# A change to a kernel

A Trainium2 kernel in raw Bass. Each change is traced through the code before it is run; then its result is given, and at the end why.

## The inputs

From the reference program:

~~~python
kernel_name = 'mk_gps_d2_gnn_r8_052da7'
~~~

The reference program's inputs, by name, type and shape:

~~~text
x: float32 [6250, 256]
src: int32 [200000]
dst: int32 [200000]
edge_type_8: int32 [200000]
L0_gnn_Wp: float32 [256, 256]
L0_gnn_a_src: float32 [1, 8, 32]
L0_gnn_a_trg: float32 [1, 8, 32]
L0_gnn_Wskip: float32 [256, 256]
L0_gnn_bias: float32 [256]
L0_mix_Wq: float32 [256, 256]
L0_mix_Wk: float32 [256, 256]
L0_mix_Wv: float32 [256, 256]
L0_mix_Wm: float32 [256, 256]
L0_mix_W1: float32 [512, 512]
L0_mix_W2: float32 [512, 256]
L0_mix_g1: float32 [256]
L0_mix_b1: float32 [256]
L0_mix_g2: float32 [256]
L0_mix_b2: float32 [256]
L0_ffn_W_fx: float32 [256, 512]
L0_ffn_b_fx: float32 [512]
L0_ffn_W_x: float32 [256, 512]
L0_ffn_b_x: float32 [512]
L0_ffn_W_slice: float32 [64, 64]
L0_ffn_b_slice: float32 [64]
L0_ffn_W_q: float32 [64, 64]
L0_ffn_W_k: float32 [64, 64]
L0_ffn_W_v: float32 [64, 64]
L0_ffn_W_out: float32 [512, 256]
L0_ffn_b_out: float32 [256]
L0_ffn_temperature: float32 [1, 8, 1, 1]
L1_gnn_weight: float32 [8, 256, 256]
L1_gnn_bias: float32 [256]
L1_mix_Wqkv: float32 [768, 256]
L1_mix_bqkv: float32 [768]
L1_mix_Wproj: float32 [256, 256]
L1_mix_bproj: float32 [256]
L1_mix_temperature: float32 [1, 8, 1, 1]
L1_ffn_gate_w: float32 [256, 8]
L1_ffn_gate_b: float32 [8]
L1_ffn_W1: float32 [8, 256, 512]
L1_ffn_b1: float32 [8, 512]
L1_ffn_W2: float32 [8, 512, 256]
L1_ffn_b2: float32 [8, 256]
~~~

## The kernel

This version passes the check below. Parts that the changes do not touch are left out, as marked.

~~~python
import struct
from contextlib import ExitStack
import concourse.bass as bass
from concourse import mybir
ALU = mybir.AluOpType
ACT = mybir.ActivationFunctionType
AX = mybir.AxisListType
F32 = mybir.dt.float32
BF16 = mybir.dt.bfloat16
I32 = mybir.dt.int32
I16 = mybir.dt.int16
RMAX = bass.bass_isa.ReduceOp.max
N, C, E = 6250, 256, 200000
P = 125
NT = N // P
H, D = 8, 32
EC = E // P
LANES = 128
CH = (E + NT * (LANES - 1)) // LANES
G = 13
# ... lines 21 to 52 left out
def constants(nc, m):
    sb = m.sb
    m.ident = sb("ident", [128, 128], F32)
    m.ones = sb("ones", [128, 128], F32)
# ... lines 57 to 59 left out
    with m.block() as block:
        @block.gpsimd
        def _(pool):
            pool.memset(m.ident[:, :], 0.0).then_inc(m.s_const, 1)
            pool.memset(m.ones[:, :], 1.0).then_inc(m.s_const, 1)
            pool.memset(m.ones3[:, :], 1.0)
            pool.iota(m.count_p[:, :], [[1, P]], base=0, channel_multiplier=0,
                      allow_small_or_imprecise_dtypes=True)
            pool.wait_ge(m.s_const, 2)
            pool.affine_select(out=m.ident[:, :], in_=m.ident[:, :], compare_op=ALU.not_equal, fill=1.0,
                               base=0, pattern=[[-1, 128]], channel_multiplier=1)
# ... lines 71 to 124 left out
def sort_constants(nc, m, hold):
    m.spare_no = hold("spare_no", [128, NT, 2], I32)
    m.spare_node = hold("spare_node", [128, NT, 2], I32)
    p_i = hold("p_i", [128, 1], I32)
    bit = hold("bit", [128, 8], I32)
    sign = hold("sign", [128, 8], F32)
    s_iota = m.sem("s_sort_iota")
    with m.block() as block:
        @block.gpsimd
        def _(pool):
            pool.iota(p_i[:, :], [[0, 1]], base=0, channel_multiplier=1).then_inc(s_iota, 1)
            pool.iota(m.spare_no[:, :, :], [[0, NT], [128, 2]], base=0, channel_multiplier=1).then_inc(s_iota, 1)
            pool.iota(m.spare_node[:, :, :], [[128, NT], [0, 2]], base=NOBODY, channel_multiplier=0).then_inc(s_iota, 1)
# ... lines 138 to 155 left out
def sorts_and_rows(nc, m, a, row_i, node_f):
    with ExitStack() as ctx:
        sb, ps, sem = m.scope(nc, ctx)
        bits = lambda x: x.bitcast(I32)
# ... lines 160 to 167 left out
        s_fill, s_node_t, s_src = sem("se_s_fill"), sem("se_s_node_t"), sem("se_s_src")
# ... lines 169 to 190 left out
        key_a, key_b, key_c, tile_i = (pb(x, [P, EC], I32) for x in ("key_a", "key_b", "key_c", "tile_i"))
# ... lines 192 to 196 left out
        need = pb("need", [128, NT], I32)
        live = pb("live", [128, NT, 2], I32)
        spare = pb("spare", [128, NT, 2], I32)
        prep.close()
        early = ExitStack()
        eb = lambda name, shape: early.enter_context(nc.sbuf_tensor(name, shape, F32))
        prod = eb("prod", [128, 2, 2, C])
        xn = [eb(f"xn{u}", [P, C]) for u in range(2)]
# ... lines 205 to 247 left out
        with m.block() as block:
            @block.sync
            def _(sp):
                def sort_work():
                    sp.dma_start(key_a[:, :], a["src"].rearrange("(p j) -> p j", p=P)).then_inc(s_load, 16)
                    sp.dma_start(key_b[:, :], a["dst"].rearrange("(p j) -> p j", p=P)).then_inc(s_load, 16)
                    sp.dma_start(key_c[:, :], a["edge_type_8"].rearrange("(p j) -> p j", p=P)).then_inc(s_load, 16)
                    sp.dma_start(w_ps[:, :, 0:C], a["L0_gnn_Wp"].rearrange("(c p) n -> p c n", p=128)).then_inc(s_wp, 16)
                    sp.dma_start(w_ps[:, :, C:2 * C], a["L0_gnn_Wskip"].rearrange("(c p) n -> p c n", p=128)).then_inc(s_wp, 16)
                    sp.dma_start(w_kv[:, :, 0:C], a["L0_mix_Wk"].rearrange("(c p) n -> p c n", p=128)).then_inc(s_wp, 16)
                    sp.dma_start(w_kv[:, :, C:2 * C], a["L0_mix_Wv"].rearrange("(c p) n -> p c n", p=128)).then_inc(s_wp, 16)
                    sp.dma_start(a_row[:, 0, :], a["L0_gnn_a_src"].rearrange("a h f -> a (h f)").broadcast_to((128, C))).then_inc(s_wp, 16)
                    sp.dma_start(a_row[:, 1, :], a["L0_gnn_a_trg"].rearrange("a h f -> a (h f)").broadcast_to((128, C))).then_inc(s_wp, 16)
                    sp.dma_start(skip_b[:, :], a["L0_gnn_bias"].rearrange("(o c) -> o c", o=1)).then_inc(s_wp, 16)
                    sp.dma_start(w_q[:, :, :], a["L0_mix_Wq"].rearrange("(c p) n -> p c n", p=128)).then_inc(s_wq, 16)
                    sp.dma_start(w_m[:, :, :], a["L0_mix_Wm"].rearrange("(c p) n -> p c n", p=128)).then_inc(s_wq, 16)
                    sp.wait_ge(s_prep, 1)
                    sp.dma_start(key_c[:, :], a["dst"].rearrange("(p j) -> p j", p=P)).then_inc(s_load, 16)
                    sp.dma_start(key_b[:, :], a["src"].rearrange("(p j) -> p j", p=P)).then_inc(s_load, 16)
                    sp.dma_start(m.x[:, :, :], a["x"].rearrange("(t p) c -> p t c", p=P)).then_inc(s_x, 16)
                    for k in range(2 * COUNTED):
# ... lines 269 to 275 stand in the diff
                def row_work():
                    sp.wait_ge(s_zero, 3)
                    sp.dma_start(m.table0[N:N + 1, :], pad_row[:, :]).then_inc(s_pad, 16)
                    sp.dma_start(w1[:, :, :], a["L0_mix_W1"].rearrange("(c p) n -> p c n", p=128)).then_inc(s_w1, 16)
                    sp.dma_start(w2[:, :, :], a["L0_mix_W2"].rearrange("(c p) n -> p c n", p=128)).then_inc(s_w1, 16)
                    for c in range(2):
                        sp.dma_start(gb[:, 0, c:c + 1], a["L0_mix_g1"][128 * c:128 * c + 128].rearrange("(p o) -> p o", o=1)).then_inc(s_w1, 16)
                        sp.dma_start(gb[:, 1, c:c + 1], a["L0_mix_b1"][128 * c:128 * c + 128].rearrange("(p o) -> p o", o=1)).then_inc(s_w1, 16)
                    sp.dma_start(gb2[:, 0, :], a["L0_mix_g2"].rearrange("(o c) -> o c", o=1).broadcast_to((P, C))).then_inc(s_w1, 16)
                    sp.dma_start(gb2[:, 1, :], a["L0_mix_b2"].rearrange("(o c) -> o c", o=1).broadcast_to((P, C))).then_inc(s_w1, 16)
                    for k in range(6):
                        yield
                    for n in range(NT):
                        yield
                        sp.wait_ge(s_act, n + 1)
                        sp.wait_ge(s_sc, n + 1)
                        sp.dma_start(m.table0[n * P:n * P + P, :], row[n % 2][:, :]).then_inc(s_out[n % 2], 16)
                        sp.dma_start(m.skip_rows[n * P:n * P + P, :], skip[n % 2][:, :]).then_inc(s_out[n % 2], 16)
                        yield
                    yield
                    sp.wait_ge(s_out[0], 16 * NT)
                    sp.wait_ge(s_out[1], 16 * NT)
                    sp.wait_ge(s_pad, 16)
                    yield
                weave(plan, sort=sort_work(), rows=row_work())
                sp.wait_ge(s_node_t, 1)
                sp.dma_start(m.node_t.rearrange("(p e) -> p e", p=128), keys[0][:, FS // 2:FS].bitcast(BF16)).then_inc(s_fill, 16)
                sp.wait_ge(s_kept, 16)
                sp.wait_ge(s_fill, 32)
            @block.vector
            def _(dve):
                def sort_work():
                    dve.memset(pick[:, :, :], 0.0)
                    dve.drain()
                    dve.memset(pick[:, :, :].rearrange("p a b -> p (a b)")[:, 0:NT * NT:NT + 1], 1.0)
                    for s in range(2):
                        key, packed, shift, null_row = ((key_a, [key_b, key_c], 16, 0), (key_c, [key_b], 13, N))[s]
                        x = keys[2 * s]
                        dve.memset(x[:, :], struct.unpack("f", struct.pack("I", KEY_BIT | (NOWHERE << shift) | null_row))[0])
                        if s == 0:
                            dve.memset(row_i[:, CH:CH + G], 0)
                        dve.wait_ge(s_load, 48 + 32 * s)
                        dve.tensor_scalar(tile_i[:, :], key[:, :], -float(P // 2), 1.0 / P, ALU.add, ALU.mult)
                        dve.drain()
                        dve.tensor_copy(tile16[:, :], tile_i[:, :])
                        dve.scalar_tensor_tensor(out=key[:, :], in0=tile_i[:, :], scalar=float(128 - P), in1=key[:, :],
                                                 op0=ALU.mult, op1=ALU.add)
                        yield
                        if s == 0:
                            dve.scalar_tensor_tensor(out=packed[0][:, :], in0=packed[0][:, :], scalar=float(R),
# ... lines 326 to 341 left out
                        dve.tensor_scalar(wide[:, :], m.ones[0:NT, 0:128], count[:, 0:1], None, ALU.mult).then_inc(s_wide, 1)
# ... lines 343 to 348 left out
                        dve.tensor_scalar(need[:, :], need[:, :], LANES - 1, None, ALU.bitwise_and)
                        dve.drain()
                        dve.tensor_scalar(need[:, :], need[:, :], -1.0, float(LANES), ALU.mult, ALU.add)
                        dve.drain()
                        dve.tensor_scalar(need[:, :], need[:, :], LANES - 1, None, ALU.bitwise_and)
                        dve.drain()
                        dve.tensor_tensor(live[:, :, :], m.spare_no[:, :, :],
                                          need[:, :].unsqueeze(2).broadcast_to((128, NT, 2)), ALU.is_lt)
# ... lines 357 to 367 left out
                    for s in range(1):
# ... lines 369 to 444 left out
                        for h in range(2):
                            dve.tensor_scalar(bits(low), bits(buf[at][:, half * h:half * h + half]), shift, LANES - 1,
# ... lines 447 to 458 left out
                        dve.tensor_scalar(bits(buf[at][:, 0:CH]), bits(k[:, 0:CH]), shift, LANES - 1,
# ... lines 460 to 473 left out
                def row_work():
# ... lines 475 to 542 left out
                    for slot in range(-LEAD, SPAN * PAIRS + TAIL):
# ... lines 544 to 548 left out
                        if i is not None:
# ... lines 550 to 556 left out
                            for j, p_m in enumerate((p_a, p_kv)):
                                for g in range(2):
                                    ins = dve.tensor_tensor(
                                        mn[:, j, 128 * g:128 * g + 128].rearrange("p (h v) -> p h v", h=4),
                                        p_m[0:P, 132 * g:132 * g + 128].rearrange("p (h v) -> p h v", h=4),
                                        z[:, j, g, :].unsqueeze(2).broadcast_to((P, 4, 32)), ALU.mult)
# ... lines 563 to 576 left out
                        if i is not None:
# ... lines 578 to 580 left out
                            dve.tensor_tensor(hn[:, :, :], hn[:, :, :], gb2[:, 0, :].unsqueeze(1).broadcast_to((P, 2, C)),
                                              ALU.mult)
                            dve.tensor_tensor(m.x[:, 2 * i:2 * i + 2, :], m.x[:, 2 * i:2 * i + 2, :],
                                              gb2[:, 1, :].unsqueeze(1).broadcast_to((P, 2, C)), ALU.add)
# ... lines 585 to 602 left out
            def _(act):
# ... lines 604 to 627 left out
                def row_work():
# ... lines 629 to 635 left out
                    act.activation(xn[0][:, :], m.x[:, 0, :], ACT.Identity, scale=m.rstd[:, 0:1], bias=m.nmr[:, 0:1]
                                   ).then_inc(s_xn, 1)
                    yield
                    for n in range(NT):
# ... lines 640 to 642 left out
                        if n + 1 < NT:
                            act.activation(xn[1 - u][:, :], m.x[:, n + 1, :], ACT.Identity, scale=m.rstd[:, n + 1:n + 2],
# ... lines 645 to 722 left out
            def _(pe):
# ... lines 724 to 766 left out
                def row_work():
# ... lines 768 to 780 left out
                    for n in range(NT):
# ... lines 782 to 784 left out
                        for c in range(2):
                            mm = pe.transpose(p_t[:, c * P:c * P + P], xn[n % 2][:, c * 128:c * 128 + 128], m.ident[0:P, 0:P])
# ... lines 787 to 801 left out
                        pe.matmul(p_a[0:P, C:2 * C], m.ones[0:1, 0:P], skip_b[:, :], start=False, stop=False)
# ... lines 803 to 928 left out
def score_bounds(nc, m, acc, smax):
    with ExitStack() as ctx:
        sb, ps, sem = m.scope(nc, ctx)
# ... lines 932 to 936 left out
        with m.block() as block:
            @block.vector
            def _(dve):
# ... lines 940 to 952 left out
                dve.tensor_tensor(bound, m.score[:, :, H:2 * H], top[:, :].unsqueeze(1).broadcast_to((P, NT, H)), ALU.add)
# ... lines 954 to 973 left out
def attend(nc, m, row_i, node_f, acc, smax):
    with ExitStack() as ctx:
        sb, ps, sem = m.scope(nc, ctx)
# ... lines 977 to 997 left out
        with m.block() as block:
            @block.gpsimd
            def _(pool):
                pool.iota(minus_p[:, :], [[0, 1]], base=0, channel_multiplier=-1,
                          allow_small_or_imprecise_dtypes=True).then_inc(s_p, 1)
                for n in range(NG):
                    for q, gs in parts:
                        if n >= 3:
                            pool.wait_ge(s_agg, (n - 3) * G + gs[-1] + 1)
                        for g in gs:
                            pool.indirect_dma_start(out=rows[n % 3][:, g, :], out_offset=None, in_=m.table0,
                                                    in_offset=bass.IndirectOffsetOnAxis(ap=row_i[:, n * G + g:n * G + g + 1],
# ... lines 1010 to 1023 left out
            def _(act):
# ... lines 1025 to 1027 left out
                def one_hot_turned(n):
# ... lines 1029 to 1031 left out
                    act.activation(hot_t[:, :, :].rearrange("p g e -> p (g e)"), wide[n % 2][:, :], ACT.Relu, bias=m.ones[0:P, 0:1],
# ... lines 1033 to 1055 left out
            def _(dve):
                def one_hot(n, v, gs):
                    k = len(gs)
                    dve.tensor_tensor(hot[v][:, gs[0]:gs[0] + k, :], m.count_p[:, :].unsqueeze(1).broadcast_to((128, k, P)),
                                      node_f[:, bass.ds(n * G + gs[0], k)].unsqueeze(2).broadcast_to((128, k, P)),
# ... lines 1061 to 1088 left out
                def step(n, w, lap):
# ... lines 1090 to 1107 left out
                    def scale_rows(q):
                        gs = parts[q][1]
                        part = rows[v][:, gs[0]:gs[-1] + 1, :]
                        dve.tensor_tensor(part[:, :, 0:C].rearrange("p g (h f) -> p g h f", h=H),
                                          part[:, :, 0:C].rearrange("p g (h f) -> p g h f", h=H),
                                          part[:, :, C:TW].unsqueeze(3).broadcast_to((128, len(gs), H, D)),
# ... lines 1114 to 1162 left out
        sb, ps, sem = m.scope(nc, ctx)
# ... lines 1164 to 1184 left out
def attention_add(nc, m, a, acc, z):
    with ExitStack() as ctx:
        sb, ps, sem = m.scope(nc, ctx)
# ... lines 1188 to 1192 left out
        with m.block() as block:
# ... lines 1194 to 1205 left out
            def _(dve):
                for n in range(NT + 2):
# ... lines 1208 to 1213 left out
                    if n < NT:
                        dve.tensor_tensor(y[u][:, :].rearrange("p (h f) -> p h f", h=H),
                                          acc[:, n, 0:C].rearrange("p (h f) -> p h f", h=H),
                                          z[:, n, :].unsqueeze(2).broadcast_to((P, H, D)), ALU.mult)
# ... lines 1218 to 1231 left out
def slice_logits_weights(nc, m, a, w_log, b_log):
    with ExitStack() as ctx:
        sb, ps, sem = m.scope(nc, ctx)
# ... lines 1235 to 1248 left out
        with m.block() as block:
# ... lines 1250 to 1259 left out
            def _(dve):
# ... lines 1261 to 1265 left out
                dve.tensor_copy(b_x[:, :, :], b_x1[:, :].unsqueeze(2).broadcast_to((128, 4, 3)))
# ... lines 1267 to 1271 left out
                for c in range(2):
                    dve.tensor_tensor(w_log[:, c, :].rearrange("p (h g) -> p h g", h=H),
                                      p_w[c][:, :].rearrange("p (h g) -> p h g", h=H),
                                      temp[:, :].unsqueeze(2).broadcast_to((128, H, SL)), ALU.mult)
                b = b_all[:, :].rearrange("p (h g) -> p h g", h=H)
                dve.tensor_tensor(b, p_b[0:3, :].rearrange("p (h g) -> p h g", h=H),
                                  b_s[:, :].unsqueeze(1).broadcast_to((3, H, SL)), ALU.add)
                dve.drain()
                dve.tensor_tensor(b, b, temp[0:3, :].unsqueeze(2).broadcast_to((3, H, SL)), ALU.mult)
# ... lines 1281 to 1297 left out
def slice_weights(nc, m, w_log, b_log, swt, sx):
    with ExitStack() as ctx:
        sb, ps, sem = m.scope(nc, ctx)
        xn = [sb(f"sl_xn{u}", [P, C + 1], F32) for u in range(2)]
# ... lines 1302 to 1312 left out
        with m.block() as block:
            @block.scalar
            def _(act):
                act.wait_ge(s_zero, 1)
                def front(n, u):
                    if later(n):
                        act.wait_ge(s_sum, n - 1)
                    act.activation(xn[u][:, 0:C], m.x[:, n, :], ACT.Identity, scale=m.rstd[:, bass.ds(n, 1)],
# ... lines 1321 to 1333 left out
            def _(dve):
                for u in range(2):
                    dve.memset(xn[u][:, C:C + 1], 1.0)
                dve.memset(zero[:, :], 0.0)
                dve.drain().then_inc(s_zero, 1)
                def step(n, u):
# ... lines 1340 to 1346 left out
                    dve.tensor_tensor(e, l, top[:, :].unsqueeze(2).broadcast_to((P, H, SL)), ALU.subtract).then_inc(s_sub, 1)
# ... lines 1348 to 1352 left out
                    dve.tensor_tensor(e, e, total[:, :].unsqueeze(2).broadcast_to((P, H, SL)), ALU.mult).then_inc(s_sw, 1)
# ... lines 1354 to 1358 left out
            def _(pe):
# ... lines 1360 to 1362 left out
                def front(n, u):
# ... lines 1364 to 1366 left out
                    for c in range(2):
                        mm = pe.transpose(p_t[:, P * c:P * c + P], xn[u][:, 128 * c:128 * c + 128], m.ident[0:P, 0:P])
# ... lines 1369 to 1376 left out
                def step(n, u, last):
# ... lines 1378 to 1385 left out
                    for o in range(4):
                        mm = pe.matmul(p_s[o][:, 0:C + 1], w[u][:, 128 * o:128 * o + 128], xn[u][:, :],
# ... lines 1388 to 1390 left out
def slice_attention(nc, m, a, sx, w_back):
    with ExitStack() as ctx:
        sb, ps, sem = m.scope(nc, ctx)
# ... lines 1394 to 1407 left out
        wide = lambda x: x.unsqueeze(2).broadcast_to((64, H, 64))
        with m.block() as block:
# ... lines 1410 to 1418 left out
            def _(pe):
# ... lines 1420 to 1433 left out
                for h in range(H):
                    mm = pe.matmul(b[4][0:64, h:h + 1], norm[0:1, 64 * h:64 * h + 64], m.ones[0:1, 0:1], start=True, stop=True)
# ... lines 1436 to 1513 left out
        sb, ps, sem = m.scope(nc, ctx)
# ... lines 1515 to 1554 left out
def relation_table(nc, m, w, row_i, node_f):
    with ExitStack() as ctx:
        sb, ps, sem = m.scope(nc, ctx)
        bits = lambda x: x.bitcast(I32)
        Q = FS // 4
        xn = [sb(f"rt_xn{u}", [P, C], F32) for u in range(2)]
# ... lines 1561 to 1572 left out
        with m.block() as block:
# ... lines 1574 to 1583 left out
            def _(act):
                def norm(n):
                    if n >= 2:
                        act.wait_ge(s_tr, n - 1)
                    act.activation(xn[n % 2][:, :], m.x[:, n, :], ACT.Identity, scale=m.rstd[:, n:n + 1],
# ... lines 1589 to 1630 left out
            def _(dve):
                def sort_work():
# ... lines 1633 to 1674 left out
                    dve.tensor_scalar(bits(lane[:, 0:CH]), bits(k[:, 0:CH]), 16, LANES - 1,
# ... lines 1676 to 1685 left out
            def _(pe):
                def turn(n):
# ... lines 1688 to 1690 left out
                    for c in range(2):
                        mm = pe.transpose(p_t[n % 2][:, P * c:P * c + P], xn[n % 2][:, 128 * c:128 * c + 128], m.ident[0:P, 0:P])
# ... lines 1693 to 1761 left out
def relational_mix(nc, m, a, row_i, node_f, acc):
    with ExitStack() as ctx:
        sb, ps, sem = m.scope(nc, ctx)
# ... lines 1765 to 1772 left out
        xn = sb("mo_xn", [P, C], F32)
        xt = sb("mo_xt", [128, 2, P], F32)
        sq = xn
# ... lines 1776 to 1813 left out
        with nc.Block() as block:
            @block.gpsimd
            def _(pool):
                for i in range(CH // 2):
                    if i >= RING:
                        pool.wait_ge(s_agg, i - RING + 1)
                    for j in range(2):
                        pool.indirect_dma_start(out=rows[:, i % RING, j, :], out_offset=None, in_=m.table1,
                                                in_offset=bass.IndirectOffsetOnAxis(ap=row_i[:, 2 * i + j:2 * i + j + 1], axis=0)
# ... lines 1823 to 1836 left out
            def _(act):
                def row_work():
                    for f in MIX_FRAMES:
                        k, q = f + 1, f - QUAD_AT + 2
                        n, e = f - QUAD_AT, f - QUAD_AT - 1
                        for t in range(SLOTS):
                            if k < NT:
                                if t == 1:
# ... lines 1845 to 1847 left out
                                    act.activation(xn[:, :], m.x[:, k, :], ACT.Identity, scale=m.rstd[:, k:k + 1],
# ... lines 1849 to 1867 left out
                            if 0 <= q < NT:
                                if t == 2:
# ... lines 1870 to 1875 left out
                                    act.activation(xn[:, :], m.x[:, q, :], ACT.Identity, scale=m.rstd[:, q:q + 1],
# ... lines 1877 to 1899 left out
            def _(dve):
# ... lines 1901 to 1910 left out
                def unit_rows(at, u, rows_at, s_read):
                    full = at.unsqueeze(2).broadcast_to((P, H, D))
                    half = at.unsqueeze(2).broadcast_to((P, H, D // 2))
# ... lines 1914 to 1923 left out
                def row_work():
                    for f in MIX_FRAMES:
                        k, i, q = f + 1, f - QUAD_AT + 1, f - QUAD_AT + 2
                        e = f - QUAD_AT - 1
                        for t in range(SLOTS):
# ... lines 1929 to 1972 left out
                            if 0 <= e < NT and t == 1:
# ... lines 1974 to 1979 left out
                                dve.tensor_tensor(heads(y[:, :]), v[:, :, 1:HB], z[:, :].unsqueeze(2).broadcast_to((P, H, D)),
# ... lines 1981 to 2003 left out
                def one_hot(n):
                    dve.tensor_tensor(hot[n % 2][:, :, :], m.count_p[:, :].unsqueeze(1).broadcast_to((128, HOTS, P)),
                                      node_f[:, n * HOTS:n * HOTS + HOTS].unsqueeze(2).broadcast_to((128, HOTS, P)),
# ... lines 2007 to 2030 left out
                dve.tensor_copy(acc[:, :, :], y[:, :].unsqueeze(1).broadcast_to((P, NT, C)))
# ... lines 2032 to 2037 left out
            def _(pe):
# ... lines 2039 to 2042 left out
                def fold_rest(n, g, what):
                    u = n % 2
                    half = v1[u][:, 4 * g:4 * g + 4, :].rearrange("p h v -> p (h v)")
                    if what == 2:
                        return add(p_one(g), m.ones[0:P, 0:3], half)
# ... lines 2048 to 2067 left out
                def row_work():
                    for f in MIX_FRAMES:
                        k, q = f + 1, f - QUAD_AT + 2
                        o, n, e = f - 1, f - QUAD_AT, f - QUAD_AT - 1
                        for t in range(SLOTS):
                            if k < NT:
                                if t == 7:
# ... lines 2075 to 2077 left out
                                    for c in range(2):
                                        mm = pe.transpose(p_t[:, P * c:P * c + P], xn[:, 128 * c:128 * c + 128], m.ident[0:P, 0:P])
# ... lines 2080 to 2105 left out
                            if 0 <= q < NT:
                                if t == 9:
# ... lines 2108 to 2112 left out
                                    for c in range(2):
                                        mm = pe.transpose(p_t[:, P * c:P * c + P], xn[:, 128 * c:128 * c + 128], m.ident[0:P, 0:P])
# ... lines 2115 to 2189 left out
NE = 8
GT = 10
MC = (2 * N + NE * (LANES - 1)) // LANES
MG = 15
RX, RY, LA = 8, 6, 5
BIAS_AT = RX + RY
HID_AT = BIAS_AT + 2 * NE
BACK_AT = HID_AT + 4
RING_G = (NT - BACK_AT) // 2
def experts(nc, m, a, out):
    with ExitStack() as ctx:
        sb, ps, sem = m.scope(nc, ctx)
        w1 = sb("ex_w1", [128, 2, NE, FH], F32)
        w2 = sb("ex_w2", [128, NE, 4, C], F32)
        b2 = sb("ex_b2", [128, NE, C], F32)
        w_g = sb("ex_w_g", [128, 2, NE], F32)
        b_g = sb("ex_b_g", [P, NE], F32)
        space = sb("ex_space", [128, NT, C], F32)
        xn = space[0:P, :, :]
# ... lines 2209 to 2215 stand in the diff
        col = sb("ex_col", [P, NT], F32)
        over = sb("ex_over", [P, GT, NE, NE], F32)
        same = sb("ex_same", [P, GT, NE, NE], F32)
        before = sb("ex_before", [P, NE, NE], F32)
        tri_f = sb("ex_tri_f", [P, P], F32)
        tri = sb("ex_tri", [P, P], BF16)
        full = sb("ex_full", [P, P], BF16)
        sel = sb("ex_sel", [P, NT, NE], BF16)
        run = [sb(f"ex_run{u}", [P, NT, NE], F32) for u in range(2)]
        pos = sb("ex_pos", [P, NT, NE], F32)
# ... lines 2226 to 2232 stand in the diff
        xtc = [sb(f"ex_xtc{u}", [128, 2, LANES], F32) for u in range(2)]
        ht_both = sb("ex_ht", [128, 2, 4, LANES], F32)
        ht = [ht_both[:, u, :, :] for u in range(2)]
        chunk_ge = ht_both[0:1, :, :, :].rearrange("p u q n -> p (u q n)")[:, 0:MC * NE].rearrange("p (c e) -> p c e", e=NE)
        p_t = [ps(f"ex_p_t{k}", [128, 512]) for k in range(2)]
        p_g = [ps(f"ex_p_g{k}", [128, 512]) for k in range(2)]
        p_h = [ps(f"ex_p_h{k}", [128, 512]) for k in range(2)]
        p_y = [ps(f"ex_p_y{k}", [128, 512]) for k in range(2)]
        p_pre, p_tot = p_h
        p_u = p_g
        s_g, s_w, s_tri, s_xn, s_tr, s_xt, s_gate, s_logit, s_sub, s_exp, s_sel, s_pre, s_place, s_scat = (
            sem("ex_" + x) for x in ("s_g", "s_w", "s_tri", "s_xn", "s_tr", "s_xt", "s_gate", "s_logit", "s_sub", "s_exp",
                                     "s_sel", "s_pre", "s_place", "s_scat"))
        s_b1, s_tc, s_xtc, s_h, s_hid, s_gelu, s_u, s_ht, s_y, s_ys, s_fin, s_out = (sem("ex_" + x) for x in (
            "s_b1", "s_tc", "s_xtc", "s_h", "s_hid", "s_gelu", "s_u", "s_ht", "s_y", "s_ys", "s_fin", "s_out"))
        s_xs = [sem(f"ex_s_xs{r}") for r in range(RX)]
        s_st = [sem(f"ex_s_st{r}") for r in range(RY)]
        s_back = [sem(f"ex_s_back{r}") for r in range(RING_G)]
        pairs = NT // 2
        def experts_of(engine, g):
            return nc.values_load_multi_w_load_instructions(
                chunk_e[0:1, MG * g:MG * g + MG], engines=[engine], min_val=0, max_val=NE - 1,
                skip_runtime_bounds_check_because="the number of an expert is a count from 0, made at most NE - 1")[1]
        with m.block() as block:
            @block.sync
            def _(sp):
                sp.dma_start(w_g[:, :, :], a["L1_ffn_gate_w"].rearrange("(c p) e -> p c e", p=128)).then_inc(s_g, 16)
                sp.dma_start(b_g[:, :], a["L1_ffn_gate_b"].rearrange("(o e) -> o e", o=1).broadcast_to((P, NE))).then_inc(s_g, 16)
                for c in range(2):
                    sp.dma_start(w1[:, c, :, :], a["L1_ffn_W1"][:, 128 * c:128 * c + 128, :].rearrange("e p n -> p e n")).then_inc(s_w, 16)
                for k in range(4):
                    sp.dma_start(w2[:, :, k, :], a["L1_ffn_W2"][:, 128 * k:128 * k + 128, :].rearrange("e p n -> p e n")).then_inc(s_w, 16)
                sp.dma_start(b2[:, :, :], a["L1_ffn_b2"].rearrange("(o e) c -> o e c", o=1).broadcast_to((128, NE, C))).then_inc(s_w, 16)
                sp.wait_ge(s_scat, 32 * NT)
                sp.dma_start(b1, a["L1_ffn_b1"].rearrange("(o e) n -> o e n", o=1).broadcast_to((128, NE, FH))).then_inc(s_b1, 16)
                for c in range(MC + LA):
                    if c < MC:
                        if c >= RX:
                            sp.wait_ge(s_tc, c - RX + 1)
                        sp.dma_start(xs[:, c % RX, :], m.moe_in[LANES * c:LANES * c + LANES, :]).then_inc(s_xs[c % RX], 16)
                    if c >= LA:
                        k = c - LA
                        sp.wait_ge(s_ys, k + 1)
                        sp.dma_start(m.moe_out[LANES * k:LANES * k + LANES, :], ys[:, k % RY, :]).then_inc(s_st[k % RY], 16)
                for k in range(NT // 5):
                    sp.wait_ge(s_fin, 5 * k + 5)
                    sp.dma_start(out.rearrange("(t p) c -> p t c", p=P)[:, 5 * k:5 * k + 5, :],
                                 m.x[:, 5 * k:5 * k + 5, :]).then_inc(s_out, 16)
                sp.wait_ge(s_out, 16 * (NT // 5))
            @block.scalar
            def _(act):
                def exps(g):
                    act.wait_ge(s_sub, g + 1)
                    act.activation(prob[:, GT * g:GT * g + GT, :], prob[:, GT * g:GT * g + GT, :], ACT.Exp).then_inc(s_exp, 1)
                for i in range(pairs):
                    for j in range(2):
                        n = 2 * i + j
                        ins = act.activation(xn[:, n, :], m.x[:, n, :], ACT.Identity, scale=m.rstd[:, n:n + 1],
                                             bias=m.nmr[:, n:n + 1])
                    ins.then_inc(s_xn, 1)
                    if i >= 7 and (i - 7) % 5 == 0:
                        exps((i - 7) // 5)
                exps(NT // GT - 1)
                for c in range(-2, MC - 1):
                    if c + 1 >= 0:
                        act.wait_ge(s_u, c + 2)
                        if c >= 1:
                            act.wait_ge(s_y, c)
                        act.copy(ht[(c + 1) % 2].rearrange("p q n -> p (q n)"), p_u[(c + 1) % 2][:, :]).then_inc(s_ht, 1)
                    if c + 2 < MC:
                        act.wait_ge(s_hid, c + 3)
                        act.activation(hid[c % 2], hid[c % 2], ACT.Gelu).then_inc(s_gelu, 1)
            @block.gpsimd
            def _(pool):
                pool.affine_select(out=before[:, :, :], in_=m.ones[0:P, 0:NE * NE].rearrange("p (e j) -> p e j", e=NE),
                                   compare_op=ALU.is_gt, fill=0.0, base=0, pattern=[[1, NE], [-1, NE]],
# ... lines 2309 to 2320 stand in the diff
                    r = n % RING_G
                    if n >= RING_G:
                        pool.wait_ge(s_fin, n - RING_G + 1)
                    for k in range(2):
                        pool.indirect_dma_start(out=back[:, r, k, :], out_offset=None, in_=m.moe_out,
                                                in_offset=bass.IndirectOffsetOnAxis(ap=place[:, k, n:n + 1], axis=0)
                                                ).then_inc(s_back[r], 16)
            @block.vector
            def _(dve):
                def logits(g):
                    part, c = prob[:, GT * g:GT * g + GT, :], col[:, GT * g:GT * g + GT]
                    dve.wait_ge(s_gate, 5 * g + 5)
                    dve.tensor_tensor(part, p_g[g % 2][0:P, 0:GT * NE].rearrange("p (t e) -> p t e", e=NE),
                                      b_g[:, :].unsqueeze(1).broadcast_to((P, GT, NE)), ALU.add).then_inc(s_logit, 1)
                    dve.drain()
                    dve.tensor_reduce(c, part, AX.X, ALU.max)
                    dve.drain()
                    dve.tensor_tensor(part, part, c.unsqueeze(2).broadcast_to((P, GT, NE)), ALU.subtract).then_inc(s_sub, 1)
                def ranks(g):
                    part, c = prob[:, GT * g:GT * g + GT, :], col[:, GT * g:GT * g + GT]
                    dve.wait_ge(s_exp, g + 1)
                    dve.tensor_reduce(c, part, AX.X, ALU.add)
                    dve.drain()
                    dve.reciprocal(c, c)
                    dve.drain()
                    dve.tensor_tensor(part, part, c.unsqueeze(2).broadcast_to((P, GT, NE)), ALU.mult)
                    dve.drain()
                    own = part.unsqueeze(3).broadcast_to((P, GT, NE, NE))
                    other = part.unsqueeze(2).broadcast_to((P, GT, NE, NE))
                    dve.tensor_tensor(same[:, :, :, :], other, own, ALU.is_equal)
                    dve.tensor_tensor(over[:, :, :, :], other, own, ALU.is_gt)
                    dve.drain()
                    dve.tensor_tensor(same[:, :, :, :], same[:, :, :, :],
                                      before[:, :, :].unsqueeze(1).broadcast_to((P, GT, NE, NE)), ALU.mult)
                    dve.drain()
# ... lines 2356 to 2362 stand in the diff
                for i in range(pairs):
                    dve.wait_ge(s_tr, i + 1)
                    if i >= 2:
                        dve.wait_ge(s_gate, i - 1)
                    dve.tensor_copy(xt[i % 2][:, :, :].rearrange("p c n -> p (c n)"), p_t[i % 2][:, 0:4 * P]).then_inc(s_xt, 1)
                    if i >= 5 and i % 5 == 0:
                        logits(i // 5 - 1)
                    if i >= 7 and (i - 7) % 5 == 0:
                        ranks((i - 7) // 5)
                logits(NT // GT - 1)
                ranks(NT // GT - 1)
                dve.drain()
                dve.tensor_scalar(sel[:, :, :], rank[:, :, :], 2.0, None, ALU.is_lt).then_inc(s_sel, 1)
                dve.wait_ge(s_pre, 1)
                tot = p_tot[0:P, 0:NT * NE].rearrange("p (t e) -> p t e", e=NE)
                dve.tensor_copy(run[0][:, :, :], tot)
                dve.drain()
                at, k = 0, 1
# ... lines 2381 to 2385 left out
                dve.tensor_scalar(num_i[:, :], run[at][:, NT - 1, :], float(LANES - 1), None, ALU.add)
# ... lines 2387 to 2389 left out
                dve.tensor_tensor(pos[:, :, :], pos[:, :, :], p_pre[0:P, 0:NT * NE].rearrange("p (t e) -> p t e", e=NE), ALU.add)
                dve.drain()
                dve.tensor_copy(num[0][:, :], num_i[:, :])
                dve.drain()
                for s, k in enumerate((1, 2, 4)):
                    dve.tensor_tensor(num[(s + 1) % 2][:, k:NE], num[s % 2][:, k:NE], num[s % 2][:, 0:NE - k], ALU.add)
                    dve.tensor_copy(num[(s + 1) % 2][:, 0:k], num[s % 2][:, 0:k])
                    dve.drain()
                dve.tensor_tensor(base[:, :], num[1][:, :], num_i[:, :], ALU.subtract)
                dve.drain()
                dve.scalar_tensor_tensor(out=pos[:, :, :], in0=base[:, :].unsqueeze(1).broadcast_to((P, NT, NE)),
                                         scalar=float(LANES), in1=pos[:, :, :], op0=ALU.mult, op1=ALU.add)
                dve.drain()
                for k in range(2):
                    dve.scalar_tensor_tensor(out=run[k][:, :, :], in0=rank[:, :, :], scalar=float(k), in1=pos[:, :, :],
                                             op0=ALU.is_equal, op1=ALU.mult)
                dve.drain()
# ... lines 2407 to 2413 stand in the diff
                dve.tensor_reduce(chunk_f[:, :], chunk_ge[:, :, :], AX.X, ALU.add)
                dve.drain()
                dve.tensor_scalar(chunk_e[:, :], chunk_f[:, :], float(NE - 1), None, ALU.min).then_inc(s_place, 1)
                for k in range(2):
                    dve.scalar_tensor_tensor(out=run[k][:, :, :], in0=rank[:, :, :], scalar=float(k), in1=prob[:, :, :],
                                             op0=ALU.is_equal, op1=ALU.mult)
                dve.drain()
                for k in range(2):
                    dve.tensor_reduce(cw[:, k, :], run[k][:, :, :], AX.X, ALU.add)
                dve.wait_ge(s_w, 112)
                lists = {}
                def copy_turned(c):
                    dve.wait_ge(s_tc, c + 1)
                    if c >= 2:
                        dve.wait_ge(s_h, c - 1)
                    dve.tensor_copy(xtc[c % 2][:, :, :].rearrange("p c n -> p (c n)"), p_t[c % 2][:, 0:2 * LANES]).then_inc(s_xtc, 1)
                for c in range(-3, MC):
                    if 0 <= c + 2 < MC:
# ... lines 2432 to 2434 left out
                        dve.wait_ge(s_h, k + 1)
                        if k == 0:
                            dve.wait_ge(s_b1, 16)
                        if k >= 2:
                            dve.wait_ge(s_u, k - 1)
                        dve.tensor_tensor(hid[k % 2], p_h[k % 2][:, :],
                                          b1[:, bass.ds(lists[k // MG][k % MG], 1), :].rearrange("p o n -> p (o n)"),
                                          ALU.add).then_inc(s_hid, 1)
                    if c + 3 < MC:
                        copy_turned(c + 3)
                    if c >= 0:
                        dve.wait_ge(s_y, c + 1)
                        if c >= RY:
                            dve.wait_ge(s_st[c % RY], 16 * (c // RY))
                        dve.tensor_tensor(ys[:, c % RY, :], p_y[c % 2][:, 0:C],
                                          b2[:, bass.ds(lists[c // MG][c % MG], 1), :].rearrange("p o c -> p (o c)"),
                                          ALU.add).then_inc(s_ys, 1)
# ... lines 2452 to 2462 stand in the diff
                def gate(i):
                    pe.wait_ge(s_xt, i + 1)
                    g = i // 5
                    if g >= 2 and i % 5 == 0:
                        pe.wait_ge(s_logit, g - 1)
                    for j in range(2):
                        at = NE * (2 * (i % 5) + j)
                        for c in range(2):
                            mm = pe.matmul(p_g[g % 2][0:P, at:at + NE], xt[i % 2][:, c, P * j:P * j + P], w_g[:, c, :],
                                           start=c == 0, stop=c == 1)
                    mm.then_inc(s_gate, 1)
                for i in range(pairs):
                    pe.wait_ge(s_xn, i + 1)
                    if i >= 2:
                        pe.wait_ge(s_xt, i - 1)
                    for c in range(2):
                        for j in range(2):
                            at = (2 * c + j) * P
                            mm = pe.transpose(p_t[i % 2][:, at:at + P], xn[:, 2 * i + j, 128 * c:128 * c + 128], m.ident[0:P, 0:P])
# ... lines 2482 to 2489 left out
                def turn(c):
# ... lines 2491 to 2493 left out
                    for k in range(2):
                        mm = pe.transpose(p_t[c % 2][:, LANES * k:LANES * k + LANES], xs[:, c % RX, 128 * k:128 * k + 128],
# ... lines 2496 to 2505 left out
                def turn_hidden(c):
# ... lines 2507 to 2509 left out
                    for q in range(4):
                        mm = pe.transpose(p_u[c % 2][:, LANES * q:LANES * q + LANES], hid[c % 2][:, 128 * q:128 * q + 128],
# ... lines 2512 to 2522 left out
                pe.wait_ge(s_place, 2)
                lists = {}
                for c in range(-3, MC):
                    if 0 <= c + 2 < MC:
# ... lines 2527 to 2530 left out
                    if 0 <= c + 1 < MC:
                        turn_hidden(c + 1)
                    if c + 3 < MC:
# ... lines 2534 to 2536 left out
def program(nc, a, out):
    with ExitStack() as ctx:
        m = Shared()
        m.sb = lambda name, shape, dt: ctx.enter_context(nc.sbuf_tensor(name, shape, dt))
        m.sem = lambda name: ctx.enter_context(nc.semaphore(name))
# ... lines 2542 to 2544 left out
            m.blocks += 1
            return m.blocks
        m.next_block = next_block
        spent = []
        def phase_semaphore(name):
            spent.append(nc.alloc_semaphore(name))
            return spent[-1]
        def clear_semaphores():
            nc.all_engine_barrier()
            nc.clear_and_free_semaphores(spent)
            nc.all_engine_barrier()
            spent.clear()
        def scope(nc, inner):
            return (lambda name, shape, dt: inner.enter_context(nc.sbuf_tensor(name, shape, dt)),
                    lambda name, shape: inner.enter_context(nc.psum_tensor(name, shape, F32)),
                    phase_semaphore)
        m.scope = scope
        m.table0 = nc.dram_tensor("table0", (N + 1, TW), F32).ap()
# ... lines 2563 to 2570 stand in the diff
        m.rstd = m.sb("rstd", [P, NT], F32)
        m.nmr = m.sb("nmr", [P, NT], F32)
        m.tmp = m.sb("tmp", [P, NT * 8], F32)
        m.flip = m.sb("flip", [128, 9], F32)
        m.src_keys = nc.dram_tensor("src_keys", (128, FS), F32).ap()
        sorted_edges = ctx.enter_context(ExitStack())
        early = lambda name, shape, dt: sorted_edges.enter_context(nc.sbuf_tensor(name, shape, dt))
        m.score = early("score", [P, NT, 2 * H], F32)
        m.tile_dst = early("tile_dst", [1, CH], I16)
        sort_constants(nc, m, early)
        row_dst = early("row_dst", [LANES, CH + G], I32)
        node_dst = early("node_dst", [LANES, CH], BF16)
        sorts_and_rows(nc, m, a, row_dst, node_dst)
        clear_semaphores()
        with ExitStack() as attention:
            hold = lambda name, shape, dt: attention.enter_context(nc.sbuf_tensor(name, shape, dt))
            acc = hold("acc", [P, NT, TW], F32)
# ... lines 2588 to 2597 left out
        with ExitStack() as relational:
            hold = lambda name, shape, dt: relational.enter_context(nc.sbuf_tensor(name, shape, dt))
            m.tile_src = hold("tile_src", [1, CH], I16)
            row_src = hold("row_src", [LANES, CH + G], I32)
            node_src = hold("node_src", [LANES, CH], BF16)
# ... lines 2603 to 2646 left out
def kernel(**inputs):
# ... lines 2648 to 2653 left out
    for name in _INS:
# ... lines 2655 to 2657 left out
        aps[name] = nc.dram_tensor(f"in_{name}", v.shape, _mybir.dt.from_np(v.dtype), kind="ExternalInput").ap()
    out = nc.dram_tensor("out_x", (N, C), F32, kind="ExternalOutput").ap()
# ... lines 2660 to 2662 left out
~~~

## The check

Each version is built for the chip and then run in the instruction-level simulator with its race detector on. The run must end, and the outputs must be finite and agree with the reference within bounds. A version can fail by a data race, a semaphore race, a deadlock, NaN or inf, wrong values, a read of memory that it has not written, or a refusal by the build. The simulator fills memory that was never written with NaN and refuses most reads of bytes that still belong to an earlier tile.

## Change 1, to the kernel above

~~~diff
--- before.py
+++ after.py
@@ -269,7 +269,7 @@
                         yield
                     sp.wait_ge(s_src, 1)
                     sp.dma_start(m.src_keys, keys[0][:, :]).then_inc(s_kept, 16)
-                    sp.dma_start(m.moe_in.rearrange("(p a) (h c) -> p (a h) c", p=LANES, h=2),
+                    sp.dma_start(m.moe_in[0:MC * LANES, :].rearrange("(p a) (h c) -> p (a h) c", p=LANES, h=2),
                                  m.ones[:, :].unsqueeze(1).broadcast_to((128, 2 * MC, 128))).then_inc(s_fill, 16)
                     for k in range(SORTED):
                         yield
@@ -2209,7 +2209,7 @@
         xs, ys = space[:, 0:RX, :], space[:, RX:RX + RY, :]
         b1 = space[:, BIAS_AT:HID_AT, :].rearrange("p (e h) c -> p e (h c)", h=2)
         hid = [space[:, HID_AT + 2 * u:HID_AT + 2 * u + 2, :].rearrange("p h c -> p (h c)") for u in range(2)]
-        back = space[0:P, BACK_AT:BACK_AT + 2 * RING_G, :].rearrange("p (r k) c -> p r k c", k=2)
+        back = space[:, BACK_AT:BACK_AT + 2 * RING_G, :].rearrange("p (r k) c -> p r k c", k=2)
         xt = [sb(f"ex_xt{u}", [128, 2, 2 * P], F32) for u in range(2)]
         prob = sb("ex_prob", [P, NT, NE], F32)
         rank = sb("ex_rank", [P, NT, NE], F32)
@@ -2226,7 +2226,7 @@
         num = [sb(f"ex_num{u}", [P, NE], F32) for u in range(2)]
         num_i = sb("ex_num_i", [P, NE], I32)
         base = sb("ex_base", [P, NE], F32)
-        place = sb("ex_place", [P, 2, NT], I32)
+        place = sb("ex_place", [128, 2, NT], I32)
         cw = sb("ex_cw", [P, 2, NT], F32)
         chunk_f = sb("ex_chunk_f", [1, MC], F32)
         chunk_e = sb("ex_chunk_e", [1, MC], I16)
@@ -2309,12 +2309,13 @@
                                    channel_multiplier=0).then_inc(s_tri, 1)
                 pool.affine_select(out=tri_f[:, :], in_=m.ones[0:P, 0:P], compare_op=ALU.is_gt, fill=0.0, base=0,
                                    pattern=[[1, P]], channel_multiplier=-1).then_inc(s_tri, 1)
+                pool.iota(place[:, :, :], [[0, 2], [0, NT]], base=MC * LANES, channel_multiplier=1).then_inc(s_tri, 1)
                 pool.wait_ge(s_xn, pairs)
                 pool.wait_ge(s_place, 1)
                 for n in range(NT):
                     for k in range(2):
                         pool.indirect_dma_start(out=m.moe_in, out_offset=bass.IndirectOffsetOnAxis(ap=place[:, k, n:n + 1], axis=0),
-                                                in_=xn[:, n, :], in_offset=None).then_inc(s_scat, 16)
+                                                in_=space[:, n, :], in_offset=None).then_inc(s_scat, 16)
                 for r in range(RY):
                     pool.wait_ge(s_st[r], 16 * ((MC - 1 - r) // RY + 1))
                 for n in range(NT):
@@ -2356,7 +2357,7 @@
                     dve.tensor_tensor(over[:, :, :, :], over[:, :, :, :], same[:, :, :, :], ALU.add)
                     dve.drain()
                     dve.tensor_reduce(rank[:, GT * g:GT * g + GT, :], over[:, :, :, :], AX.X, ALU.add)
-                dve.wait_ge(s_tri, 2)
+                dve.wait_ge(s_tri, 3)
                 dve.wait_ge(s_g, 32)
                 dve.tensor_copy(tri[:, :], tri_f[:, :])
                 dve.memset(full[:, :], 1.0)
@@ -2407,7 +2408,7 @@
                 for k in range(2):
                     dve.tensor_reduce(cw[:, k, :], run[k][:, :, :], AX.X, ALU.add)
                 dve.drain()
-                dve.tensor_copy(place[:, :, :], cw[:, :, :]).then_inc(s_place, 1)
+                dve.tensor_copy(place[0:P, :, :], cw[:, :, :]).then_inc(s_place, 1)
                 dve.tensor_tensor(chunk_ge[:, :, :], m.count_p[0:1, 0:MC].unsqueeze(2).broadcast_to((1, MC, NE)),
                                   num[1][0:1, :].unsqueeze(1).broadcast_to((1, MC, NE)), ALU.is_ge)
                 dve.drain()
@@ -2452,11 +2453,11 @@
                 for n in range(NT):
                     r = n % RING_G
                     dve.wait_ge(s_back[r], 32 * (n // RING_G + 1))
-                    dve.scalar_tensor_tensor(out=back[:, r, 0, :], in0=back[:, r, 0, :], scalar=cw[:, 0, n:n + 1], in1=m.x[:, n, :],
+                    dve.scalar_tensor_tensor(out=back[0:P, r, 0, :], in0=back[0:P, r, 0, :], scalar=cw[:, 0, n:n + 1], in1=m.x[:, n, :],
                                              op0=ALU.mult, op1=ALU.add)
                     dve.drain()
-                    dve.scalar_tensor_tensor(out=m.x[:, n, :], in0=back[:, r, 1, :], scalar=cw[:, 1, n:n + 1],
-                                             in1=back[:, r, 0, :], op0=ALU.mult, op1=ALU.add).then_inc(s_fin, 1)
+                    dve.scalar_tensor_tensor(out=m.x[:, n, :], in0=back[0:P, r, 1, :], scalar=cw[:, 1, n:n + 1],
+                                             in1=back[0:P, r, 0, :], op0=ALU.mult, op1=ALU.add).then_inc(s_fin, 1)
             @block.tensor
             def _(pe):
                 pe.wait_ge(s_g, 32)
@@ -2563,8 +2564,8 @@
         m.skip_rows = nc.dram_tensor("skip_rows", (N, C), F32).ap()
         m.table1 = nc.dram_tensor("table1", (R * N, C), F32).ap()
         m.node_t = nc.dram_tensor("node_t", (FS * LANES,), BF16).ap()
-        m.moe_in = nc.dram_tensor("moe_in", (MC * LANES, C), F32).ap()
-        m.moe_out = nc.dram_tensor("moe_out", (MC * LANES, C), F32).ap()
+        m.moe_in = nc.dram_tensor("moe_in", ((MC + 1) * LANES, C), F32).ap()
+        m.moe_out = nc.dram_tensor("moe_out", ((MC + 1) * LANES, C), F32).ap()
         constants(nc, m)
         m.x = m.sb("x", [P, NT, C], F32)
         m.mean = m.sb("mean", [P, NT], F32)
~~~

### Trace

1. The hunks, in order.
 - The SP fill of `m.moe_in` is cut to rows `0:MC * LANES`.
 - `back` becomes a view of all 128 partitions of `space`.
 - `place` goes from `[P, 2, NT]` to `[128, 2, NT]`, I32.
 - Pool gains an `iota` over all of `place`, with an increment of `s_tri`; the scatter source goes from `xn[:, n, :]` to `space[:, n, :]`.
 - The DVE wait on `s_tri` goes from 2 to 3.
 - The copy of `cw` goes into `place[0:P, :, :]`.
 - The two final combines read and write `back[0:P, ...]`.
 - `moe_in` and `moe_out` each gain LANES rows.

2. Sizes. N = 6250, P = 125, NT = 50, NE = 8. MC = (12500 + 8 * 127) // 128 = 13516 // 128 = 105. MC * LANES = 13440, and the DRAM tensors now have 106 * 128 = 13568 rows. The fill still covers 13440 rows: 128 partitions times 2 * 105 runs of 128 floats, which is 13440 * 256 elements, equal to 128 * 210 * 128 = 3440640. Both shapes agree. Rows 13440 to 13567 of `moe_in` get no fill.

3. SBUF space. A tensor reserves its bytes on every partition, so `place` stays at 2 * 50 * 4 = 400 bytes per partition. `space` was already `[128, NT, C]`. Nothing grows.

4. Are the new indices in bounds? `pool.iota(place..., [[0, 2], [0, NT]], base=MC * LANES, channel_multiplier=1)` gives partition p the value 13440 + p. Partitions 125, 126 and 127 keep 13565, 13566 and 13567, the last being the final row of the enlarged tensors. An index one larger would be outside; these are inside.

5. Is the write of `place` ordered? The iota increments `s_tri` as its third increment; the first two come from the `affine_select` instructions. DVE has `dve.wait_ge(s_tri, 3)` before its pair loop, then much later `dve.tensor_copy(place[0:P, :, :], cw[:, :, :]).then_inc(s_place, 1)`. Partitions 0 to 124 are therefore overwritten after the iota completed. Pool waits `s_place` for 1 before its first scatter, and that increment follows the DVE wait on 3, so partitions 125 to 127 are complete as well. The three increments have one engine as source, and 3 is the full count. No loose order appears on `place` or `s_tri`.

6. Start partitions and shapes of the DVE operands. `back[0:P, r, k, :]` is `[125, 256]`, the same as `m.x[:, n, :]`, and starts at partition 0. `cw` remains `[P, 2, NT]` and matches `place[0:P]`. These are legal, and the arithmetic never takes partitions 125 to 127 of `back`.

7. Who writes what the scatter reads? The scatter now has `in_=space[:, n, :]`, 128 partitions by 256 floats. The producer is `ins = act.activation(xn[:, n, :], m.x[:, n, :], ACT.Identity, ...)`, where `xn = space[0:P, :, :]`. That writes partitions 0 to 124 for each n. `m.x` itself has only 125 partitions.
 At n = 0, k = 0 the DMA reads `space[125:128, 0, :]`, which is 3 * 1024 bytes. The question is whether something else under `space` writes them earlier.

8. Candidates for that write. `xs` is `space[:, 0:RX, :]`, loaded by SP, but only after `sp.wait_ge(s_scat, 32 * NT)`, i.e. 1600, which needs all 100 scatters. `b1` (slots 14 to 29) is loaded after the same wait. `ys` (slots 6 to 11) and `hid` (slots 30 to 33) are results of chunks, downstream of `xs`. `back` (slots 34 to 49) is gathered after the `s_st` waits, later still. The printed experts block has no memset of `space`; the added Pool line initialises `place` only. So for n = 0, a middle n = 25 and n = 49 alike, the three last partitions have no writer under this tensor before the read. They hold either the NaN fill or the bytes of a tensor of an earlier phase. The new code depends on rows nobody produced.

9. The gather side. `indirect_dma_start(out=back[:, r, k, :], in_=m.moe_out, ...)` with indices 13565 to 13567 reads three rows of `moe_out`. SP stores `m.moe_out[LANES * k:LANES * k + LANES, :]` for k = 0 to 104, the last being rows 13312 to 13439. Rows 13440 and above of `moe_out` have no writer at all. This is a second read of unwritten memory, met on all 100 gathers.

10. Could the values reach an output? The chunk loads are `m.moe_in[LANES * c:LANES * c + LANES, :]` for c up to 104, again ending at row 13439. The dump rows are not loaded, and the combines use `back[0:P]`. The numbers in `out` would stay right; only the reads themselves are at fault.

11. Writes to the dump rows. Scatters at (n, k) = (0, 0) and (0, 1) both write rows 13565 to 13567, with no wait between them, and so do all 100. The Trainium skill's DMA page says that two DMAs through one engine or queue have no guaranteed write order, and that the completion semaphore is the ordering available. Before the change the real tokens had distinct rows, so no two scatters touched the same row. Now they do, which is a write-write overlap that a detector following actual rows would see. It needs the second scatter, whereas the unwritten source belongs to the first.

12. Reuse of `space` after the scatters. SP waits for 1600 on `s_scat`: 100 scatters times 16, unchanged by partition count. The wider `back` write in slots 34 to 49 comes after the stores, which follow the scatters. That order closes.

13. Weighing. Bounds, shapes, space and `s_tri` hold. The earliest fault, present on every schedule, is the first scatter's read of `space[125:128, 0, :]`, followed by the unordered duplicate rows and then the unwritten `moe_out` rows. A pass would require such unused reads to go unremarked, and the repeated rows too. The forecast is a refusal over memory not written, with a race or a NaN report as the nearest alternatives.

Verdict before the run: it reads memory that it has not written, or goes out of bounds (chance of passing: 14 in 100).

### Result

The version read memory that it had not written, or went out of bounds.

~~~text
RuntimeError: Attempt to read data for sbuf tensor ex_space (id: 195) accessed memory that's potentially conflicting with
  - ag_rows (line 2559, 
~~~

## Trying a fix

Step 8 found it: `ex_space` is the scatter source `space[:, n, :]`, whose partitions 125 to 127 have no writer and likely still hold `ag_rows` bytes. The message is cut after line 2559. Steps 9 and 11 name the unwritten `moe_out` rows and repeated dump rows, mended too.

~~~diff
--- before.py
+++ after.py
@@ -301,6 +301,8 @@
                 sp.wait_ge(s_node_t, 1)
                 sp.dma_start(m.node_t.rearrange("(p e) -> p e", p=128), keys[0][:, FS // 2:FS].bitcast(BF16)).then_inc(s_fill, 16)
+                sp.dma_start(m.moe_out[MC * LANES:MC * LANES + (LANES - P) * 2 * NT, :].rearrange("(p a) (h c) -> p (a h) c", p=2 * NT, h=2),
+                             m.ones[0:2 * NT, :].unsqueeze(1).broadcast_to((2 * NT, 2 * (LANES - P), 128))).then_inc(s_fill, 16)
                 sp.wait_ge(s_kept, 16)
-                sp.wait_ge(s_fill, 32)
+                sp.wait_ge(s_fill, 48)
             @block.vector
             def _(dve):
@@ -2282,4 +2284,5 @@
             @block.scalar
             def _(act):
+                act.wait_ge(s_tri, 4)
                 def exps(g):
                     act.wait_ge(s_sub, g + 1)
@@ -2310,5 +2313,7 @@
                 pool.affine_select(out=tri_f[:, :], in_=m.ones[0:P, 0:P], compare_op=ALU.is_gt, fill=0.0, base=0,
                                    pattern=[[1, P]], channel_multiplier=-1).then_inc(s_tri, 1)
-                pool.iota(place[:, :, :], [[0, 2], [0, NT]], base=MC * LANES, channel_multiplier=1).then_inc(s_tri, 1)
+                pool.iota(place[:, :, :], [[NT, 2], [1, NT]], base=MC * LANES - P * 2 * NT,
+                          channel_multiplier=2 * NT).then_inc(s_tri, 1)
+                pool.memset(space[96:128, :, :], 0.0).then_inc(s_tri, 1)
                 pool.wait_ge(s_xn, pairs)
                 pool.wait_ge(s_place, 1)
@@ -2358,5 +2363,5 @@
                     dve.drain()
                     dve.tensor_reduce(rank[:, GT * g:GT * g + GT, :], over[:, :, :, :], AX.X, ALU.add)
-                dve.wait_ge(s_tri, 3)
+                dve.wait_ge(s_tri, 4)
                 dve.wait_ge(s_g, 32)
                 dve.tensor_copy(tri[:, :], tri_f[:, :])
@@ -2565,6 +2570,6 @@
         m.table1 = nc.dram_tensor("table1", (R * N, C), F32).ap()
         m.node_t = nc.dram_tensor("node_t", (FS * LANES,), BF16).ap()
-        m.moe_in = nc.dram_tensor("moe_in", ((MC + 1) * LANES, C), F32).ap()
-        m.moe_out = nc.dram_tensor("moe_out", ((MC + 1) * LANES, C), F32).ap()
+        m.moe_in = nc.dram_tensor("moe_in", (MC * LANES + (LANES - P) * 2 * NT, C), F32).ap()
+        m.moe_out = nc.dram_tensor("moe_out", (MC * LANES + (LANES - P) * 2 * NT, C), F32).ap()
         constants(nc, m)
         m.x = m.sb("x", [P, NT, C], F32)
~~~

The memset from partition 96 precedes every ACT write through `s_tri` at 4, so all 128 source partitions are written. Dump indices run from 13440 to 13739, each used by one scatter and its gather, and the `moe_out` rows are filled first. SBUF stays the same size. The remaining risks are a left-out use of `s_tri` or `s_fill`, a limit of the build on the iota steps, or some rule on the wider DMAs; a pass is likely. Chance of passing: 82 in 100.

The patched version failed with a data race.

~~~text
RaceCondition: Serialization hazard (Pool instruction with Q7 core 6 writing SBUF partitions 96-111 then Pool instruction with Q7 core 0 writing SBUF partitions 96-111): the earlier instruction is Pool instruction #3247 and engine Pool is only synchronized with Pool instructions through #3243 when the current instruction issues; two Q7 cores both reading, or both writing, the same 16 SBUF partitions at the same time can corrupt data and hang the Pool engine (seen on trn2 hardware). Make the Pool engine wait for the earlier instruction's completion before it issues the current one.
Earlier instruction:
I-102218 :  PL Iota out=[dt.int32@ex_place_set:[[100, 128], [1, 100]]] pattern=[[50, 2], [1, 50]] base=940 channel_multiplier=100  update:S[ex_s_tri]++1
Current instruction:
[cut]
~~~

### A second try, on top of the first

The run gives no word on the memory fault: the check stopped at a hazard that the first patch brought in. The message names Pool instruction #3247, the `iota` over `ex_place_set`, against a second Pool instruction; its text is cut, but the core numbers match the new `pool.memset(space[96:128, :, :], 0.0)`. The iota starts at partition 0, so core 6 writes 96-111. The memset starts at partition 96, so core 0 writes 96-111. Nothing made Pool wait between them, and it was synchronised only through #3243. The `then_inc(s_tri, 1)` of the iota raises the count but holds nothing back. Pool has to wait for `s_tri` at 3, the full count of both `affine_select` instructions and the iota, before the memset. A wait here keeps the order of increments and every other count.

~~~diff
--- before.py
+++ after.py
@@ -2315,4 +2315,5 @@
                 pool.iota(place[:, :, :], [[NT, 2], [1, NT]], base=MC * LANES - P * 2 * NT,
                           channel_multiplier=2 * NT).then_inc(s_tri, 1)
+                pool.wait_ge(s_tri, 3)
                 pool.memset(space[96:128, :, :], 0.0).then_inc(s_tri, 1)
                 pool.wait_ge(s_xn, pairs)
~~~

All three earlier increments come from Pool instructions that wait on no other engine here, so the new wait cannot deadlock, and it puts the iota and both selects before the memset. The next Pool work waits for `s_xn` and `s_place`, which follow `s_tri` at 4. What remains is whatever the early stop hid: the repeated-row cure, the `moe_out` fill, and the wider scatters and gathers. Each looks ordered and in bounds. Chance of passing: 84 in 100.

The patched version passed the check.

The run confirms that the whole patch satisfies the check; it was not run on a chip. Clearing partitions 96 to 127 before ACT writes cures the unwritten source. No run tested the `moe_out` fill or the distinct dump rows alone. The full 128-partition DMAs stay. ACT gives up its overlap with this Pool setup, and DVE's wait for 4 is more order than needed: 3 covers the iota.

## Why change 1 failed

The deciding rule is the checker's: most reads of bytes that still belong to an earlier tile are refused, this DMA's source read among them. Before the change `xn[:, n, :]` kept the scatter to the partitions that ACT had written.

The second fault came from the first patch. In a Pool compute instruction the Q7 cores are counted from the operand's start partition, so two such instructions with different starts can put two cores on the same 16 partitions. The hazard is real on trn2, and the GPSIMD page of the Trainium skill says that consecutive Pool instructions are no barrier between cores. Between two Pool instructions an increment orders nothing until Pool waits on it, or on an increment that follows another engine's wait on it.

For the original read only the checker objects. By the code, the stale rows go to rows 13565 to 13567 of `moe_in`. Chunk loads end at row 13439, and the combines read `back[0:P, ...]`, so the values never reach `out`.

The trace in hindsight. The forecast was right. Steps 7 and 8 decided it, by finding no writer for `space[125:128, n, :]` before the scatter.

Step 8 has one false number: "`ys` (slots 6 to 11)". With RX = 8 and RY = 6, `space[:, RX:RX + RY, :]` is slots 8 to 13. The finding stands.

The message settles step 8's open choice: an earlier tile's bytes, not never-written ones.

The unwritten rows of step 9 and the repeated rows of step 11 were not reached. The patched version has neither. It fills 300 rows of `moe_out` from row 13440 and waits for `s_fill` at 48. Its `iota` gives partition p the values 13440 + 100(p - 125) + 50k + n, which for partitions 125 to 127 are 300 distinct rows up to 13739, the last row of tensors of 13740 rows.

To carry over. When a DMA operand is widened from the used partitions to all 128, look for a writer of the added partitions before the first read, and for rows that padding indices repeat or that nobody wrote. When a Pool instruction is added to clear them, compare its start partition with those of the Pool instructions before and after it; where two of them put different cores on the same 16 partitions, both reading or both writing, Pool must wait for the earlier one's completion.
